# A change to a kernel

A Trainium2 kernel in raw Bass. Each change is traced through the code before it is run; then its result is given, and at the end why.

## The inputs

From the reference program:

~~~python
kernel_name = 'mk_conv_seq_d1_conv_nchw128_3d322e'
~~~

The reference program's inputs, by name, type and shape:

~~~text
x: float32 [32, 128, 56, 56]
L0_conv_w1: float32 [128, 128, 3, 3]
L0_conv_alpha1: float32 [1]
L0_conv_gamma1: float32 [128]
L0_conv_beta1: float32 [128]
L0_conv_w2: float32 [128, 128, 3, 3]
L0_conv_alpha2: float32 [1]
L0_conv_gamma2: float32 [128]
L0_conv_beta2: float32 [128]
~~~

## The kernel

This version passes the check below. Parts that the changes do not touch are left out, as marked.

~~~python
from contextlib import ExitStack
import concourse.bass as bass
import numpy as np
from concourse import mybir
F32 = mybir.dt.float32
F32R = mybir.dt.float32r
BF16 = mybir.dt.bfloat16
ALU = mybir.AluOpType
ACT = mybir.ActivationFunctionType
BN_EPS = 1e-5
Q_MIN, Q_MAX = -4.0, 3.0
ROUND = 12582912.0
SCALE = 24.0
SLOTS = 10
XBUFS = 7
ARENA_XBUFS = 6
KEPT = 4
HALVED = 2
def residual_block(nc, x, w1, alpha1, gamma1, beta1, w2, alpha2, gamma2, beta2, out):
# ... lines 20 to 51 stand in the diff
    oi = out.rearrange("b c h w -> b c (h w)")
    y1_dram = nc.dram_tensor("conv1_spill", (SPILL, C, PIX), F32, kind="Internal").ap()
    y2_dram = nc.dram_tensor("conv2_spill", (SPILL, C, PIX), F32, kind="Internal").ap()
    with ExitStack() as ctx:
        def sb(name, shape, dt):
            return ctx.enter_context(nc.sbuf_tensor(name, shape, dt))
# ... lines 58 to 84 stand in the diff
        alpha = sb("alpha_s", [C, 2], F32)
        alpha_squared = sb("alpha_squared", [C, 2], F32)
# ... lines 87 to 93 stand in the diff
        psum = ctx.enter_context(nc.psum_tensor("conv_psum", [C, 8, 512], F32))
        w_raw = [slots[:, SLOTS - 1, W + k * C * TAPS:W + (k + 1) * C * TAPS] for k in range(2)]
        w_int = [slots[:, SLOTS - 2, W:W + C * SUMS // 2].bitcast(BF16),
                 nc.alloc_sbuf_tensor_at("w2_int", [C, SUMS * C], BF16,
                                         offset=w2_base + PIX * 4 - SUMS * C * 2)[:, :]]
# ... lines 99 to 110 left out
        w_int_ready = [sem("w1_int_ready"), sem("w2_int_ready")]
        transposed = sem("transposed")
        wT_ready = sem("wT_ready")
        x_landed = [sem(f"x_landed{b}") for b in range(2)]
        y1_landed = [sem(f"y1_landed{b}") for b in range(2)]
        y1_stored = [sem(f"y1_stored{b}") for b in range(2)]
# ... lines 117 to 127 stand in the diff
        chunk_done = sem("chunk_done")
        evac_done = sem("evac_done")
        squared = sem("squared")
        totalled = sem("totalled")
        shift_ready = sem("shift_ready")
# ... lines 133 to 135 left out
        res_landed = [sem(f"res_landed{b}") for b in range(XBUFS)]
        y2_landed = [sem(f"y2_landed{b}") for b in range(XBUFS)]
# ... lines 138 to 155 stand in the diff
        def two_of_four(p, r0, first):
            rows = slot(p, r0, r0 + WINO).rearrange("c (r n) -> c r n", n=4 * W)
# ... lines 158 to 162 left out
        def rows_of(ap):
            return ap.rearrange("c (r w) -> c r w", w=W)
        def window(plane, r0, r1):
            at = LEAD + r0 * PITCH
            return plane[:, at:at + (r1 - r0) * PITCH].rearrange("c (r w) -> c r w", w=PITCH)[:, :, 0:W]
        def run_length(rows):
            return (rows * PITCH - 1 + 1) // 2 * 2
        def run(plane, r0, r1, shift):
            at = LEAD + r0 * PITCH + shift
            return plane[:, at:at + run_length(r1 - r0)]
        def bank_run(bank, rows):
            return psum[:, bank, 0:run_length(rows)]
        def bank_rows(bank, rows):
            at = bank * 512 - min(bank, 1)
# ... lines 177 to 188 stand in the diff
            return psum[:, W_BANK[k][h], :].bitcast(BF16)
        def clip_taps(k):
# ... lines 191 to 212 left out
            return out_stored[j % XBUFS], 16 * sum(len(parts_of(i)) for i in range(j % XBUFS, j + 1, XBUFS))
        block = ctx.enter_context(nc.Block())
# ... lines 215 to 221 stand in the diff
            sp.dma_start(w_raw[0], w1.rearrange("o c a b -> o (c a b)")).then_inc(w_landed[0], 16)
            top = (WINO - 1) * W
            sp.dma_start(slot(0, WINO - 1, H), xi[0, :, top:PIX]).then_inc(x0_rest_landed, 16)
            sp.dma_start(slot(0, 0, WINO - 1), xi[0, :, 0:top]).then_inc(x0_top_landed, 16)
            sp.dma_start(slot(1), xi[1]).then_inc(x_landed[1], 16)
# ... lines 227 to 233 stand in the diff
                    sp.wait_ge(w_int_ready[1], 1)
                if old is not None:
                    squared_through(old)
                    sp.wait_ge(y1_stored[b], lot * 16 + 16)
                sp.dma_start(slot(m), dram_image(xi, m)).then_inc(x_landed[b], 16)
            def phase1_store(k, b, lot):
                squared_through(k)
                if not (isinstance(lot, int) and lot == 0):
                    sp.wait_ge(y1_stored[b], lot * 16)
                sp.dma_start(dram_image(y1_dram, k), slot(k)).then_inc(y1_stored[b], 16)
# ... lines 244 to 277 left out
            def load_residual(j):
                sp.dma_start(xbuf[j % XBUFS], xi[FINAL[j][1]]).then_inc(res_landed[j % XBUFS], 16)
# ... lines 280 to 300 stand in the diff
                    sp.wait_ge(added, PARTS_BEFORE[j + 1])
                    load_residual(j + XBUFS)
                if j + TURN < IMAGES and FINAL[j + TURN][2] is not None:
                    load_y2(j + TURN)
            for j in range(IMAGES - XBUFS, IMAGES):
                sp.wait_ge(*stored(j))
        @block.gpsimd
        def _(pool):
            nc.gpsimd.memset(minus_half[:, :], -0.5).then_inc(half_ready, 1)
            nc.gpsimd.memset(ident[:, :], 0.0).then_inc(ident_zeroed, 1)
# ... lines 311 to 332 stand in the diff
        def _(act):
            for k, v in enumerate((gamma1, beta1, gamma2, beta2)):
                act.dma_start(gb[:, k:k + 1], v.rearrange("(c n) -> c n", n=1)).then_inc(small_landed, 16)
            def take(k, h, first, end, plane, scale):
                n = end - first
                nc.scalar.activation(wT[k][:, first:end, :],
                                     w_bank(k, h)[:, plane * C:(plane + n) * C].rearrange("c (t o) -> c t o", o=C),
                                     ACT.Copy, scale=scale).then_inc(wT_ready, 1)
# ... lines 341 to 351 left out
            def take_w2(h):
# ... lines 353 to 356 left out
                if h == 1:
                    take(1, 1, 8, 9, 0, SCALE)
                    take(1, 1, 12, 18, 1, -SCALE / 6)
# ... lines 360 to 400 stand in the diff
                nc.scalar.activation(into, y, ACT.Square,
                                     bias=minus_shift[:, phase:phase + 1],
                                     accum_out=sums[b][:, col:col + 1]).then_inc(squared, 1)
            def relu(m, part):
# ... lines 405 to 488 stand in the diff
                    count = PARTS_BEFORE[j] + n + 1
# ... lines 490 to 495 left out
                    act.dma_start(oi[image][:, r0 * W:r1 * W], z).then_inc(out_stored[j % XBUFS], 16)
        @block.vector
        def _(dve):
            steps = [0]
            def link(ins):
                steps[0] += 1
                ins.then_inc(dve_step, 1)
                dve.wait_ge(dve_step, steps[0])
# ... lines 504 to 513 left out
            def stt(out, in0, scalar, in1):
                return nc.vector.scalar_tensor_tensor(out=out, in0=in0, scalar=scalar, in1=in1,
                                                      op0=ALU.mult, op1=ALU.add)
            def at_least(semaphore, count):
                if not (isinstance(count, int) and count == 0):
                    dve.wait_ge(semaphore, count)
            def q_of(j, n=1):
# ... lines 521 to 611 stand in the diff
                al = alpha[:, phase:phase + 1]
                gm, be = (gb[:, 2 * phase + k:2 * phase + k + 1] for k in range(2))
# ... lines 614 to 622 left out
                nc.vector.tensor_scalar(v, t, BN_EPS, None, ALU.add).then_inc(var_ready, 1)
# ... lines 624 to 626 left out
                dve.wait_ge(var_ready, phase + 1)
                dve.wait_ge(powed, phase + 1)
# ... lines 629 to 631 left out
                nc.vector.tensor_scalar(affine[:, phase, 1:2], minus_mean, affine[:, phase, 0:1], be,
# ... lines 633 to 643 stand in the diff
            integer_taps(0).then_inc(w_int_ready[0], 1)
            lo_direct(0, 0)
            dve.wait_ge(w_int_ready[0], 1)
            for n in range(SUM_OPS - 1):
                link(sum_taps(0, n))
# ... lines 649 to 691 stand in the diff
            for j, (p, _, spilled) in enumerate(FINAL):
# ... lines 693 to 697 left out
                for r0, r1 in parts_of(j):
                    z = slot(p, r0, r1)
                    nc.vector.scalar_tensor_tensor(out=z, in0=z, scalar=affine[:, 1, 0:1],
                                                   in1=xbuf[b][:, r0 * W:r1 * W],
                                                   op0=ALU.mult, op1=ALU.add).then_inc(added, 1)
        @block.tensor
        def _(pe):
            def transpose_lot(k, h):
                first, end = W_LOTS[k][h]
                for t in range(first, end):
# ... lines 708 to 744 stand in the diff
                    for half in range(2):
                        last = nc.tensor.matmul(bank_run(CHUNK_BANK[j], r1 - r0),
                                                w[:, kh * 3 + kw, :],
# ... lines 748 to 790 stand in the diff
    import concourse.bacc as bacc
# ... lines 792 to 794 left out
    for name in _INS:
        a = np.ascontiguousarray(inputs[name])
        arrays[f"in_{name}"] = a
        args.append(nc.dram_tensor(f"in_{name}", a.shape, mybir.dt.from_np(a.dtype), kind="ExternalInput").ap())
# ... lines 799 to 802 left out
~~~

## The check

Each version is built for the chip and then run in the instruction-level simulator with its race detector on. The run must end, and the outputs must be finite and agree with the reference within bounds. A version can fail by a data race, a semaphore race, a deadlock, NaN or inf, wrong values, a read of memory that it has not written, or a refusal by the build. The simulator fills memory that was never written with NaN and refuses most reads of bytes that still belong to an earlier tile.

## Change 1, to the kernel above

~~~diff
--- before.py
+++ after.py
@@ -20,32 +20,38 @@
     IMAGES, C, H, W = x.shape
     TAPS = w1.shape[2] * w1.shape[3]
     PIX = H * W
-    TILES = 9
+    GROUPS = 2
+    G_TILES = 5
+    TILES = GROUPS * G_TILES
     WINO = 4 * TILES
     N = TILES * W
-    CHUNKS = [(36, 43), (43, 50), (50, 56)]
+    CHUNKS = [(40, 48), (48, 56)]
     NC = len(CHUNKS)
     PITCH = W + 1
+    N_RUN = TILES * PITCH
+    N_SIZE = (N_RUN + 7) // 8 * 8
     LEAD = 1
     M = 6
     PAIRS = M // 2
-    M_BANK = range(M)
-    CHUNK_BANK = [6, 7, 6]
+    QUAD = 4
+    M_BANK = [2, 4, 6, 0, 4, 6]
+    CHUNK_BANK = [2, 3]
     D_ROWS = H - WINO + 1
     D_PLANE = LEAD + D_ROWS * PITCH + 1
-    V_PLANE = LEAD + M * TILES * PITCH
+    P_PLANE = (LEAD + 2 * TILES * PITCH + 7) // 8 * 8
+    D_SIZE = (D_PLANE + 7) // 8 * 8
     RELU_PARTS = [(WINO - 1, H), (0, WINO - 1)]
     NR = len(RELU_PARTS)
     SUMS = TAPS + 12
     WEIGHTS = TAPS + 15
     M_WEIGHT = [12, 15, 18, 21, 9, 6]
     NSQ = 3
-    SUM_COLS = 4 + NC
+    SUM_COLS = 4 + NC + 4
     COLS = SUM_COLS + NSQ
     SPILL = IMAGES - SLOTS
     STEPS = 2 * IMAGES
     AHEAD = 3
-    PADS = 2 * 4 + 2
+    PADS = 2 * (2 * PAIRS + 2) + 2
     LSQ_G = float(np.float32(1.0) / np.sqrt(np.float32(float(C * C * TAPS) * Q_MAX)))
     assert C == 128 and CHUNKS[0][0] == WINO and CHUNKS[-1][1] == H and SLOTS % 2 == 0 and SPILL % 2 == 0
     xi = x.rearrange("b c h w -> b c (h w)")
@@ -58,27 +64,33 @@
         def sem(name):
             return ctx.enter_context(nc.semaphore(name))
         slots = sb("slots", [C, SLOTS, W + PIX], F32)
-        AT = [0, PIX, 2 * PIX, 3 * PIX, 4 * PIX, 5 * PIX]
-        TEMPS = 5 * PIX + 2 * ((D_PLANE + 7) // 8 * 8)
-        size = TEMPS + 4 * N
-        assert WEIGHTS * C <= PIX and 6 * TILES * W <= PIX and V_PLANE <= PIX and size >= ARENA_XBUFS * PIX
+        AT_W, AT_D = 0, PIX
+        AT_QP = AT_D + 2 * D_SIZE + 2 * N_SIZE
+        AT_V = AT_QP + 6 * N
+        AT_P = AT_V + M * N
+        TEMPS = AT_P + 2 * PAIRS * P_PLANE
+        XBUF_AT = [AT_W, AT_QP + 6 * N - PIX, AT_V, AT_D, AT_P, TEMPS - PIX]
+        size = TEMPS + 2 * N_SIZE
+        assert WEIGHTS * C <= PIX and AT_D + PIX <= XBUF_AT[1] and 6 * N >= PIX
+        assert AT_P + PIX <= AT_P + 3 * P_PLANE <= TEMPS - PIX
         base = (nc.sbuf_base + 31) // 32 * 32
         sb("plane_arena", [C, size], F32)
         def placed(name, n, dt, start):
             return nc.alloc_sbuf_tensor_at(name, [C, n], dt, offset=base + start * 4)
-        w1T = nc.alloc_sbuf_tensor_at("w1T", [C, WEIGHTS, C], F32R, offset=base + AT[0] * 4)
+        w1T = nc.alloc_sbuf_tensor_at("w1T", [C, WEIGHTS, C], F32R, offset=base + AT_W * 4)
         w2_base = (nc.sbuf_base + 31) // 32 * 32
         sb("w2_arena", [C, PIX], F32)
         wT = [w1T, nc.alloc_sbuf_tensor_at("w2T", [C, WEIGHTS, C], F32R, offset=w2_base)]
-        q_rows = placed("q_rows", 4 * N, F32, AT[1])
-        p_rows = placed("p_rows", 2 * N, F32, AT[1] + 4 * N)
-        v_rows = placed("v_rows", M * N, F32, AT[2])
-        v_plane = [placed(f"v_{part}", V_PLANE, F32R, AT[3 + k]) for k, part in enumerate(("hi", "lo"))]
-        d_plane = [placed(f"d_{part}", D_PLANE, F32R, AT[5] + k * ((D_PLANE + 7) // 8 * 8))
-                   for k, part in enumerate(("hi", "lo"))]
-        m1, m3, d1, s1 = (placed(name, N, F32, TEMPS + k * N) for k, name in enumerate(("m1", "m3", "d1", "s1")))
-        xbuf = [placed(f"xbuf{b}", PIX, F32, b * PIX)[:, :] for b in range(ARENA_XBUFS)]
-        xbuf.insert(5, nc.alloc_sbuf_tensor_at("xbuf_w2", [C, PIX], F32, offset=w2_base)[:, :])
+        q_rows = placed("q_rows", 4 * N, F32, AT_QP)
+        p_rows = placed("p_rows", 2 * N, F32, AT_QP + 4 * N)
+        v_rows = placed("v_rows", M * N, F32, AT_V)
+        v_plane = [[placed(f"v{k}_{part}", P_PLANE, F32R, AT_P + (2 * k + h) * P_PLANE) for k in range(PAIRS)]
+                   for h, part in enumerate(("hi", "lo"))]
+        d_plane = [placed(f"d_{part}", D_PLANE, F32R, AT_D + h * D_SIZE) for h, part in enumerate(("hi", "lo"))]
+        m1, m3 = (placed(name, N_RUN, F32, AT_D + 2 * D_SIZE + k * N_SIZE) for k, name in enumerate(("m1", "m3")))
+        d1, s1 = (placed(name, N_RUN, F32, TEMPS + k * N_SIZE) for k, name in enumerate(("d1", "s1")))
+        xbuf = [placed(f"xbuf{b}", PIX, F32, XBUF_AT[b])[:, :] for b in range(ARENA_XBUFS)]
+        xbuf.append(nc.alloc_sbuf_tensor_at("xbuf_w2", [C, PIX], F32, offset=w2_base)[:, :])
         ident = sb("ident", [C, C], BF16)
         alpha_in = sb("alpha_in", [C, 2], F32)
         gb = sb("gamma_beta", [C, 4], F32)
@@ -87,7 +99,7 @@
         tiny = sb("tiny", [C, 16], F32)
         minus_half = sb("minus_half", [C, 1], F32)
         affine = sb("affine", [C, 2, 2], F32)
-        squares = sb("squares", [C, (H - WINO) * W], BF16)
+        squares = sb("squares", [C, 2 * N], BF16)
         sums = [sb(f"sums{b}", [C, COLS], F32) for b in range(2)]
         totals = sb("totals", [C, 2, COLS], F32)
         minus_shift = sb("minus_shift", [C, 2], F32)
@@ -117,11 +129,14 @@
         y2_stored = [sem(f"y2_stored{b}") for b in range(2)]
         qp_ready = sem("qp_ready")
         v_ready = sem("v_ready")
-        hi_ready = sem("hi_ready")
-        lo_ready = sem("lo_ready")
-        pool_lo_ready = sem("pool_lo_ready")
+        hi_ready = [sem(f"hi{k}_ready") for k in range(PAIRS)]
+        lo_ready = [sem(f"lo{k}_ready") for k in range(PAIRS)]
+        direct_hi_ready = sem("direct_hi_ready")
+        direct_lo_ready = sem("direct_lo_ready")
         relu_ready = sem("relu_ready")
         m_done = sem("m_done")
+        outer_done = sem("outer_done")
+        outer_rows_ready = sem("outer_rows_ready")
         m_copied = sem("m_copied")
         sums_ready = sem("sums_ready")
         rows_ready = sem("rows_ready")
@@ -138,18 +153,17 @@
         added = sem("added")
         final_ready = sem("final_ready")
         out_stored = [sem(f"out_stored{b}") for b in range(XBUFS)]
-        HI = PAIRS + 1
-        LO = 1
-        PLO = 3
         SR = 6
         RR = 4
+        OR = 4
+        OD = 2
         def slot(p, r0=0, r1=H):
             a, b = (r0 + 1) * W, (r1 + 1) * W
             if isinstance(p, int):
                 return slots[:, p % SLOTS, a:b]
             return slots[:, bass.ds(p % SLOTS, 1), a:b].rearrange("c s n -> c (s n)")
         def every_fourth(p, r0):
-            return slot(p, 0, WINO).rearrange("c (r four w) -> c r four w", four=4, w=W)[:, :, r0, :]
+            return slot(p, 0, WINO).rearrange("c (g r four w) -> c g r four w", g=GROUPS, four=4, w=W)[:, :, :, r0, :]
         def outer_two(p):
             rows = slot(p, 0, WINO).rearrange("c (r four w) -> c r four w", four=4, w=W)
             return rows[:, :, 0:4:3, :]
@@ -177,12 +191,22 @@
             flat = psum.rearrange("c b n -> c (b n)")[:, at:at + rows * PITCH]
             col = min(bank, 1)
             return flat.rearrange("c (r w) -> c r w", w=PITCH)[:, :, col:col + W]
+        def group_rows(bank):
+            return psum[:, bank:bank + GROUPS, 0:G_TILES * PITCH].rearrange("c g (r w) -> c g r w", w=PITCH)[:, :, :, 0:W]
+        G_RUN = run_length(G_TILES)
+        def group_runs(bank):
+            return psum[:, bank:bank + GROUPS, 0:G_RUN]
+        def grouped(ap):
+            return ap.rearrange("c (g n) -> c g n", g=GROUPS)[:, :, 0:G_RUN]
+        def rows_in_group(ap, grp):
+            return ap[:, grp * G_TILES * PITCH:(grp + 1) * G_TILES * PITCH].rearrange(
+                "c (r w) -> c r w", w=PITCH)[:, :, 0:W]
         def pair_window(half, k):
-            return window(v_plane[half], 2 * k * TILES, 2 * (k + 1) * TILES)
+            return window(v_plane[half][k], 0, 2 * TILES)
         def pair_rows(k):
             return rows_of(v_rows[:, 2 * k * N:2 * (k + 1) * N])
         W_LOTS = [[(0, 8), (8, 9), (9, 17), (17, SUMS)], [(0, 8), (8, 16), (16, SUMS)]]
-        W_BANK = [[0, 1, 2, 3], [6, 7, 0]]
+        W_BANK = [[0, 1, 4, 5], [2, 3, 0]]
         EXPLICIT = 10
         TAKES = 6
         def w_bank(k, h):
@@ -215,7 +239,7 @@
         @block.sync
         def _(sp):
             def squared_through(g):
-                sp.wait_ge(squared, g * NSQ + NSQ)
+                sp.wait_ge(squared, g * NSQ + (NSQ + 1))
             for k, a in enumerate((alpha1, alpha2)):
                 sp.dma_start(alpha_in[:, k:k + 1], a.rearrange("(a n) -> a n", a=1).to_broadcast([C, 1])
                              ).then_inc(alpha_landed, 16)
@@ -227,7 +251,7 @@
             sp.dma_start(w_raw[1], w2.rearrange("o c a b -> o (c a b)")).then_inc(w_landed[1], 16)
             sp.dma_start(slot(2), xi[2]).then_inc(x_landed[0], 16)
             def phase1_load(m, b, old=None, lot=None):
-                sp.wait_ge(v_ready, (m - 2) * PAIRS + PAIRS)
+                sp.wait_ge(qp_ready, (m - 2) * 2 + 2)
                 if isinstance(m, int) and m == SLOTS - 2:
                     sp.wait_ge(wT_ready, TAKES)
                 if isinstance(m, int) and m == SLOTS - 1:
@@ -280,21 +304,22 @@
             def load_y2(j):
                 sp.wait_ge(*stored(j - TURN))
                 sp.dma_start(slot(FINAL[j][0]), y2_dram[FINAL[j][2]]).then_inc(y2_landed[j % XBUFS], 16)
-            sp.wait_ge(m_done, IMAGES * M + 1)
+            sp.wait_ge(m_done, IMAGES * QUAD + 1)
             load_residual(0)
             sp.wait_ge(v_ready, STEPS * PAIRS)
             load_residual(1)
-            sp.wait_ge(lo_ready, STEPS * LO)
-            sp.wait_ge(pool_lo_ready, STEPS * PLO)
+            for k in range(PAIRS):
+                sp.wait_ge(lo_ready[k], STEPS)
             load_residual(2)
+            sp.wait_ge(chunk_done, STEPS * NC)
+            sp.wait_ge(sums_ready, STEPS * SR - 2)
+            load_residual(3)
+            sp.wait_ge(m_done, STEPS * QUAD)
+            load_residual(4)
             for b in range(2):
                 sp.wait_ge(y2_stored[b], 16 * (SPILL // 2))
-            sp.wait_ge(chunk_done, STEPS * NC)
-            sp.wait_ge(m_done, STEPS * M)
-            load_residual(3)
-            load_residual(4)
+            sp.wait_ge(outer_done, STEPS * OD)
             load_residual(5)
-            sp.wait_ge(sums_ready, STEPS * SR)
             load_residual(6)
             for j in range(IMAGES):
                 if j + XBUFS < IMAGES:
@@ -311,22 +336,26 @@
             pool.wait_ge(ident_zeroed, 1)
             nc.gpsimd.affine_select(out=ident[:, :], in_=ident[:, :], compare_op=ALU.not_equal, fill=1.0, base=0,
                                     pattern=[[-1, C]], channel_multiplier=1).then_inc(ident_ready, 1)
-            for plane in (*v_plane, *d_plane):
+            for plane in (*v_plane[0], *v_plane[1], *d_plane):
                 nc.gpsimd.memset(plane[:, 0:LEAD].bitcast(F32), 0.0).then_inc(pads_ready, 1)
                 rows = (plane.shape[1] - LEAD) // PITCH
                 nc.gpsimd.memset(plane[:, LEAD:LEAD + rows * PITCH].rearrange("c (r w) -> c r w", w=PITCH)
                                  [:, :, W:PITCH].bitcast(F32), 0.0).then_inc(pads_ready, 1)
             for plane in d_plane:
                 nc.gpsimd.memset(plane[:, D_PLANE - 1:D_PLANE].bitcast(F32), 0.0).then_inc(pads_ready, 1)
-            def lo_of_pairs(g):
-                for k in range(PAIRS):
-                    pool.wait_ge(hi_ready, g * HI + (k + 2))
-                    nc.gpsimd.tensor_tensor(pair_window(1, k), pair_rows(k), pair_window(0, k).bitcast(F32),
-                                            ALU.subtract).then_inc(pool_lo_ready, 1)
+            def lo_of_pair(g, k):
+                pool.wait_ge(hi_ready[k], g + 1)
+                nc.gpsimd.tensor_tensor(pair_window(1, k), pair_rows(k), pair_window(0, k).bitcast(F32),
+                                        ALU.subtract).then_inc(lo_ready[k], 1)
             pool.wait_ge(half_ready, 1)
             for k in range(2):
-                with pool.Fori(k * IMAGES, (k + 1) * IMAGES) as g:
-                    lo_of_pairs(g)
+                lo_of_pair(k * IMAGES, 0)
+                lo_of_pair(k * IMAGES, 1)
+                with pool.Fori(k * IMAGES, (k + 1) * IMAGES - 1) as g:
+                    lo_of_pair(g, 2)
+                    lo_of_pair(g + 1, 0)
+                    lo_of_pair(g + 1, 1)
+                lo_of_pair((k + 1) * IMAGES - 1, 2)
                 pool.wait_ge(var_ready, k + 1)
                 nc.gpsimd.tensor_tensor(tiny[:, 1:2], tiny[:, 0:1], minus_half[:, :], ALU.pow).then_inc(powed, 1)
         @block.scalar
@@ -360,41 +389,46 @@
                     take(1, 1, 18, 19, 7, SCALE / 24)
                 if h == 2:
                     take(1, 2, 19, 24, 0, SCALE / 24)
-            def hi_pairs(g, pairs=range(PAIRS)):
-                for k in pairs:
-                    act.wait_ge(v_ready, g * PAIRS + (k + 1))
-                    if not (isinstance(g, int) and g == 0):
-                        act.wait_ge(m_done, g * M + (2 * k + 2 - M))
-                    nc.scalar.copy(pair_window(0, k), pair_rows(k)).then_inc(hi_ready, 1)
+            def hi_pair(g, k):
+                act.wait_ge(v_ready, g * PAIRS + (k + 1))
+                if not (isinstance(g, int) and g == 0):
+                    if k < 2:
+                        act.wait_ge(m_done, g * QUAD + (2 * k + 2 - QUAD))
+                    else:
+                        act.wait_ge(outer_done, g * OD)
+                nc.scalar.copy(pair_window(0, k), pair_rows(k)).then_inc(hi_ready[k], 1)
             def hi_direct(g, p):
                 if not (isinstance(g, int) and g == 0):
                     act.wait_ge(chunk_done, g * NC)
                 nc.scalar.copy(window(d_plane[0], 0, D_ROWS),
-                               rows_of(slot(p + SLOTS, WINO - 1))).then_inc(hi_ready, 1)
+                               rows_of(slot(p + SLOTS, WINO - 1))).then_inc(direct_hi_ready, 1)
             def take_m(g, j):
                 if not (isinstance(g, int) and g == 0):
                     act.wait_ge(sums_ready, g * SR + (2 * j + 2 - SR))
-                act.wait_ge(m_done, g * M + (2 * j + 1))
-                nc.scalar.copy(rows_of((m1, m3)[j][:, :]), bank_rows(M_BANK[2 * j], TILES)).then_inc(m_copied, 1)
+                act.wait_ge(m_done, g * QUAD + (2 * j + 1))
+                nc.scalar.copy(grouped((m1, m3)[j][:, :]), group_runs(M_BANK[2 * j])).then_inc(m_copied, 1)
             def take_chunk(g, p, b, j):
                 r0, r1 = CHUNKS[j]
                 col = 4 + j
                 act.wait_ge(chunk_done, g * NC + (j + 1))
                 nc.scalar.activation(rows_of(slot(p + SLOTS, r0, r1)), bank_rows(CHUNK_BANK[j], r1 - r0), ACT.Identity,
                                      accum_out=sums[b][:, col:col + 1]).then_inc(evac_done, 1)
-            def square(g, p, b, phase, part):
-                if not (isinstance(g, int) and g * NSQ + part == 0):
-                    act.wait_ge(squared, g * NSQ + part)
+            def square(g, p, b, phase, part, last=False):
+                order = (g * NSQ + part - 1 if part else g * NSQ - 1) + (part == 2 and not last) + 1
+                if part == 0 and isinstance(g, int) and g % IMAGES == 0:
+                    order = g * NSQ
+                if not (isinstance(order, int) and order == 0):
+                    act.wait_ge(squared, order)
                 if part == 0:
                     act.wait_ge(evac_done, g * NC + NC)
-                    y, n = slot(p + SLOTS, WINO, H), (H - WINO) * W
+                    y, n = slot(p + 2 * SLOTS, WINO, H), (H - WINO) * W
                     into = squares[:, 0:n]
                 elif part == 1:
-                    act.wait_ge(rows_ready, g * RR + 2)
+                    act.wait_ge(rows_ready, g * RR + RR)
                     y, n = two_of_four(p + SLOTS, 0, 1), 2 * N
                     into = squares[:, 0:n].rearrange("c (r n) -> c r n", n=2 * W)
                 else:
-                    act.wait_ge(rows_ready, g * RR + RR)
+                    act.wait_ge(outer_rows_ready, g * OR + OR)
                     y, n = outer_two(p + SLOTS), 2 * N
                     into = squares[:, 0:n].rearrange("c (r two w) -> c r two w", two=2, w=W)
                 col = SUM_COLS + part
@@ -405,84 +439,90 @@
                 y = slot(m + SPILL, *RELU_PARTS[part])
                 nc.scalar.activation(y, y, ACT.Relu, bias=affine[:, 0, 1:2],
                                      scale=affine[:, 0, 0:1]).then_inc(relu_ready, 1)
-            def step(g, p, b, phase, first=False, second=False, last=False, input_ready=None, relu_next=None):
+            def step(g, p, b, phase, first=False, last=False, input_ready=None, relu_next=None):
+                take_m(g, 0)
+                hi_pair(g, 2)
                 if not last:
-                    input_ready()
-                    hi_direct(g + 1, p + 1)
-                take_chunk(g, p, b, NC - 1)
-                take_m(g, 0)
-                if second:
-                    act.wait_ge(shift_ready, phase + 1)
-                if not first:
-                    square(g - 1, p + (SLOTS - 1), 1 - b, phase, 0)
+                    hi_pair(g + 1, 0)
                 take_m(g, 1)
                 if not first:
-                    square(g - 1, p + (SLOTS - 1), 1 - b, phase, 1)
                     square(g - 1, p + (SLOTS - 1), 1 - b, phase, 2)
                 if not last:
-                    hi_pairs(g + 1)
+                    hi_pair(g + 1, 1)
                 if relu_next is not None:
                     relu_next()
                 if not last:
                     if not first:
                         act.wait_ge(totalled, g)
-                    for j in range(NC - 1):
-                        take_chunk(g + 1, p + 1, 1 - b, j)
-            def finish_phase(g, p, b, phase):
-                for part in range(NSQ):
-                    square(g, p, b, phase, part)
+                    take_chunk(g + 1, p + 1, 1 - b, 0)
+                square(g, p, b, phase, 1)
+                if not last:
+                    take_chunk(g + 1, p + 1, 1 - b, 1)
+                    if input_ready is not None:
+                        input_ready()
+                        hi_direct(g + 2, p + 2)
+                    square(g + 1, p + 1, 1 - b, phase, 0)
+                if last:
+                    square(g, p, b, phase, 2, last=True)
             def phase1(n, b, lot, **kind):
                 def x_ready():
-                    act.wait_ge(x_landed[1 - b], lot * 16 + 16)
+                    act.wait_ge(x_landed[b], lot * 16 + 16)
                 step(n, n, b, 0, input_ready=x_ready, **kind)
             act.wait_ge(x0_rest_landed, 16)
             hi_direct(0, 0)
             take_w1()
-            hi_pairs(0)
-            for j in range(NC - 1):
+            hi_pair(0, 0)
+            hi_pair(0, 1)
+            for j in range(NC):
                 take_chunk(0, 0, 0, j)
-            phase1(0, 0, 0, first=True)
-            phase1(1, 1, 0, second=True)
+            act.wait_ge(x_landed[1], 16)
+            hi_direct(1, 1)
+            act.wait_ge(shift_ready, 1)
+            square(0, 0, 0, 0, 0)
+            phase1(0, 0, 1, first=True)
+            phase1(1, 1, 1)
             with act.Fori(1, (IMAGES - 2) // 2) as i:
                 for b in range(2):
-                    phase1(i * 2 + b, b, i)
-            phase1(IMAGES - 2, 0, (IMAGES - 2) // 2)
+                    phase1(i * 2 + b, b, i + 1 if b == 0 else i + 1)
+            step(IMAGES - 2, IMAGES - 2, 0, 0)
             step(IMAGES - 1, IMAGES - 1, 1, 0, last=True)
-            finish_phase(IMAGES - 1, IMAGES - 1, 1, 0)
             for h in range(3):
                 take_w2(h)
-            def phase2(m, b, first=False, second=False, last=False, landed=None):
+            def phase2(m, b, first=False, last=False, landed=None, more=True):
                 def relu_next():
                     if landed is not None:
                         act.wait_ge(y1_landed[b], landed * 16)
                     for part in range(NR):
                         relu(m + 2, part)
                 def relu_over():
-                    act.wait_ge(relu_ready, m * NR + 2 * NR)
-                step(m + IMAGES, m + SPILL, b, 1, first, second, last, relu_over,
-                     None if isinstance(m, int) and m >= IMAGES - 2 else relu_next)
+                    act.wait_ge(relu_ready, m * NR + 3 * NR)
+                step(m + IMAGES, m + SPILL, b, 1, first, last, relu_over if more else None,
+                     relu_next if more else None)
             act.wait_ge(affine_ready, 1)
             relu(0, 0)
             act.wait_ge(relu_ready, 1)
             hi_direct(IMAGES, SPILL)
             relu(0, 1)
+            hi_pair(IMAGES, 0)
             relu(1, 0)
+            hi_pair(IMAGES, 1)
             relu(1, 1)
-            hi_pairs(IMAGES, (0,))
-            take_chunk(IMAGES, SPILL, 0, 0)
-            hi_pairs(IMAGES, (1, 2))
-            take_chunk(IMAGES, SPILL, 0, 1)
+            for j in range(NC):
+                take_chunk(IMAGES, SPILL, 0, j)
+            act.wait_ge(relu_ready, 2 * NR)
+            hi_direct(IMAGES + 1, SPILL + 1)
+            act.wait_ge(shift_ready, 2)
+            square(IMAGES, SPILL, 0, 1, 0)
             phase2(0, 0, first=True)
-            phase2(1, 1, second=True)
+            phase2(1, 1)
             with act.Fori(1, (SLOTS - 2) // 2) as i:
                 for b in range(2):
                     phase2(i * 2 + b, b)
             with act.Fori((SLOTS - 2) // 2, (IMAGES - 2) // 2) as i:
                 for b in range(2):
                     phase2(i * 2 + b, b, landed=i - ((SLOTS - 2) // 2 - 1))
-            phase2(IMAGES - 2, 0)
-            phase2(IMAGES - 1, 1, last=True)
-            finish_phase(STEPS - 1, SPILL + IMAGES - 1, 1, 1)
+            phase2(IMAGES - 2, 0, more=False)
+            phase2(IMAGES - 1, 1, last=True, more=False)
             act.wait_ge(affine_ready, 2)
             for j, (p, image, _) in enumerate(FINAL):
                 for n, (r0, r1) in enumerate(parts_of(j)):
@@ -521,91 +561,91 @@
                 return q_rows[:, :].rearrange("c (i f) -> c i f", f=4 * W)[:, :, j * W:(j + n) * W]
             def p_of(j):
                 return p_rows[:, :].rearrange("c (i f) -> c i f", f=2 * W)[:, :, j * W:(j + 1) * W]
-            def make_qp(g, p):
+            def make_front(g, p, between=None):
+                v = [rows_of(v_rows[:, k * N:(k + 1) * N]) for k in range(M)]
                 at_least(v_ready, g * PAIRS)
                 stt(q_rows[:, :], slot(p, -1, WINO - 1), -4.0, slot(p, 1, WINO + 1)).then_inc(qp_ready, 1)
+                dve.wait_ge(qp_ready, g * 2 + 1)
+                at_least(lo_ready[0], g)
+                nc.vector.tensor_tensor(v[0], q_of(2), q_of(1), ALU.add)
+                nc.vector.tensor_tensor(v[1], q_of(2), q_of(1), ALU.subtract).then_inc(v_ready, 1)
+                if between is not None:
+                    between()
                 nc.vector.tensor_tensor(p_rows[:, :].rearrange("c (i f) -> c i f", f=2 * W), two_of_four(p, 0, 2),
                                         two_of_four(p, 0, 0), ALU.subtract).then_inc(qp_ready, 1)
-            def make_v(g):
-                v = [rows_of(v_rows[:, k * N:(k + 1) * N]) for k in range(M)]
-                dve.wait_ge(qp_ready, g * 2 + 1)
-                if not (isinstance(g, int) and g == 0):
-                    dve.wait_ge(pool_lo_ready, g * PLO - 2)
-                nc.vector.tensor_tensor(v[0], q_of(2), q_of(1), ALU.add)
-                nc.vector.tensor_tensor(v[1], q_of(2), q_of(1), ALU.subtract).then_inc(v_ready, 1)
                 dve.wait_ge(qp_ready, g * 2 + 2)
-                if not (isinstance(g, int) and g == 0):
-                    dve.wait_ge(pool_lo_ready, g * PLO - 1)
+                at_least(lo_ready[1], g)
                 stt(v[2], p_of(0), 2.0, p_of(1))
                 stt(v[3], p_of(0), -2.0, p_of(1)).then_inc(v_ready, 1)
-                at_least(pool_lo_ready, g * PLO)
+            def make_outer(g):
+                at_least(lo_ready[2], g)
                 both = v_rows[:, 4 * N:6 * N].rearrange("c (two r w) -> c r two w", two=2, w=W)
                 q4 = q_rows[:, :].rearrange("c (i four w) -> c i four w", four=4, w=W)
                 nc.vector.tensor_tensor(both, q4[:, :, 2:4, :], q4[:, :, 0:2, :], ALU.subtract).then_inc(v_ready, 1)
             def lo_direct(g, p):
-                dve.wait_ge(hi_ready, g * HI + 1)
+                dve.wait_ge(direct_hi_ready, g + 1)
                 nc.vector.tensor_tensor(window(d_plane[1], 0, D_ROWS), rows_of(slot(p, WINO - 1)),
                                         window(d_plane[0], 0, D_ROWS).bitcast(F32),
-                                        ALU.subtract).then_inc(lo_ready, 1)
-            m2, m3_bank, m4, m0, m5 = (bank_rows(M_BANK[k], TILES) for k in (1, 2, 3, 4, 5))
+                                        ALU.subtract).then_inc(direct_lo_ready, 1)
+            m2, m3_banks, m4 = (group_runs(M_BANK[k]) for k in (1, 2, 3))
+            d, s = grouped(d1[:, :]), grouped(s1[:, :])
             def first_difference(g):
-                at_least(rows_ready, g * RR)
+                at_least(outer_rows_ready, g * OR)
                 dve.wait_ge(m_copied, g * 2 + 1)
-                dve.wait_ge(m_done, g * M + 2)
-                nc.vector.tensor_tensor(rows_of(d1[:, :]), rows_of(m1[:, :]), m2, ALU.subtract).then_inc(sums_ready, 1)
-                nc.vector.tensor_tensor(rows_of(s1[:, :]), rows_of(m1[:, :]), m2, ALU.add).then_inc(sums_ready, 1)
+                dve.wait_ge(m_done, g * QUAD + 2)
+                nc.vector.tensor_tensor(d, grouped(m1[:, :]), m2, ALU.subtract).then_inc(sums_ready, 1)
+                nc.vector.tensor_tensor(s, grouped(m1[:, :]), m2, ALU.add).then_inc(sums_ready, 1)
             def second_difference(g):
                 dve.wait_ge(m_copied, g * 2 + 2)
-                dve.wait_ge(m_done, g * M + 4)
-                nc.vector.tensor_tensor(m3_bank, rows_of(m3[:, :]), m4, ALU.subtract).then_inc(sums_ready, 1)
-            def second_sum(g):
+                dve.wait_ge(m_done, g * QUAD + 4)
+                nc.vector.tensor_tensor(m3_banks, grouped(m3[:, :]), m4, ALU.subtract).then_inc(sums_ready, 1)
                 dve.wait_ge(sums_ready, g * SR + 3)
-                nc.vector.tensor_tensor(m4, rows_of(m3[:, :]), m4, ALU.add).then_inc(sums_ready, 1)
-            def rows_out(g, p, b):
-                d, s = rows_of(d1[:, :]), rows_of(s1[:, :])
-                d2, s2 = m3_bank, m4
-                def row(r, in0, scalar, in1):
-                    nc.vector.scalar_tensor_tensor(out=every_fourth(p, r), in0=in0, scalar=scalar, in1=in1,
-                                                   op0=ALU.mult, op1=ALU.add,
-                                                   accum_out=sums[b][:, r:r + 1]).then_inc(rows_ready, 1)
-                row(1, d2, 2.0, d)
+                nc.vector.tensor_tensor(m4, grouped(m3[:, :]), m4, ALU.add).then_inc(sums_ready, 1)
+            def row(g, p, b, r, bank, scalar, in1, ready):
+                for grp in range(GROUPS):
+                    col = r + grp * (4 + NC)
+                    in0 = psum[:, bank + grp, 0:G_TILES * PITCH].rearrange("c (r w) -> c r w", w=PITCH)[:, :, 0:W]
+                    nc.vector.scalar_tensor_tensor(out=every_fourth(p, r)[:, grp, :, :], in0=in0, scalar=scalar,
+                                                   in1=rows_in_group(in1, grp), op0=ALU.mult, op1=ALU.add,
+                                                   accum_out=sums[b][:, col:col + 1]).then_inc(ready, 1)
+            def inner_rows(g, p, b):
+                row(g, p, b, 1, M_BANK[2], 2.0, d1, rows_ready)
                 dve.wait_ge(sums_ready, g * SR + 4)
-                row(2, s2, 4.0, s)
-                dve.wait_ge(rows_ready, g * RR + 1)
-                stt(d, d2, 8.0, d).then_inc(sums_ready, 1)
-                dve.wait_ge(rows_ready, g * RR + 2)
-                stt(s, s2, 1.0, s).then_inc(sums_ready, 1)
-                dve.wait_ge(m_done, g * M + 5)
-                dve.wait_ge(sums_ready, g * SR + 6)
-                row(0, m0, 1.0, s)
-                dve.wait_ge(m_done, g * M + M)
-                row(3, m5, 1.0, d)
-            def add_totals(g, b, phase):
-                dve.wait_ge(squared, g * NSQ + NSQ)
+                row(g, p, b, 2, M_BANK[3], 4.0, s1, rows_ready)
+                dve.wait_ge(rows_ready, g * RR + RR)
+                stt(s, m4, 1.0, s).then_inc(sums_ready, 1)
+                stt(d, m3_banks, 8.0, d).then_inc(sums_ready, 1)
+            def outer_row(g, p, b, j):
+                dve.wait_ge(outer_done, g * OD + (j + 1))
+                dve.wait_ge(sums_ready, g * SR + (SR - 1 + j))
+                row(g, p, b, (0, 3)[j], M_BANK[QUAD + j], 1.0, (s1, d1)[j], outer_rows_ready)
+            def add_totals(g, b, phase, last=False):
+                dve.wait_ge(squared, g * NSQ + (NSQ if last else NSQ + 1))
                 at_least(totalled, g)
                 nc.vector.tensor_tensor(totals[:, phase, :], totals[:, phase, :], sums[b][:, :],
                                         ALU.add).then_inc(totalled, 1)
             def find_shift(g, phase):
-                dve.wait_ge(rows_ready, g * RR + RR)
-                link(nc.vector.reduce_sum(tiny[:, 13:14], sums[0][:, 0:4], mybir.AxisListType.X))
-                nc.vector.tensor_scalar(minus_shift[:, phase:phase + 1], tiny[:, 13:14], -1.0 / (WINO * W), None,
+                dve.wait_ge(evac_done, g * NC + NC)
+                link(nc.vector.reduce_sum(tiny[:, 13:14], sums[0][:, 4:4 + NC], mybir.AxisListType.X))
+                nc.vector.tensor_scalar(minus_shift[:, phase:phase + 1], tiny[:, 13:14], -1.0 / ((H - WINO) * W), None,
                                         ALU.mult).then_inc(shift_ready, 1)
-            def step(g, p, b, phase, first=False, input_ready=None):
+            def step(g, p, b, phase, first=False, last=False, input_ready=None):
+                first_difference(g)
+                second_difference(g)
+                inner_rows(g, p, b)
+                if not first and not last:
+                    add_totals(g - 1, 1 - b, phase)
+                if not last:
+                    make_outer(g + 1)
                 if input_ready is not None:
                     input_ready()
-                    make_qp(g + 1, p + 1)
-                    lo_direct(g + 1, p + 1)
-                    make_v(g + 1)
-                first_difference(g)
-                second_difference(g)
-                if not first and input_ready is not None:
+                    make_front(g + 2, p + 2, lambda: outer_row(g, p, b, 0))
+                    lo_direct(g + 2, p + 2)
+                else:
+                    outer_row(g, p, b, 0)
+                outer_row(g, p, b, 1)
+                if last:
                     add_totals(g - 1, 1 - b, phase)
-                second_sum(g)
-                rows_out(g, p, b)
-                if input_ready is None:
-                    add_totals(g - 1, 1 - b, phase)
-                if first:
-                    find_shift(g, phase)
             def batchnorm_affine(phase):
                 dve.wait_ge(totalled, IMAGES * (phase + 1))
                 n = float(IMAGES * PIX)
@@ -633,11 +673,8 @@
                                         ALU.mult, ALU.add).then_inc(affine_ready, 1)
             def phase1(n, b, lot, first=False):
                 def x_ready():
-                    dve.wait_ge(x_landed[1 - b], lot * 16 + 16)
-                step(n, n, b, 0, first, x_ready)
-            def first_planes(g, p):
-                make_qp(g, p)
-                make_v(g)
+                    dve.wait_ge(x_landed[b], lot * 16 + 16)
+                step(n, n, b, 0, first, input_ready=x_ready)
             dve.wait_ge(w_landed[0], 16)
             link(clip_taps(0))
             link(round_taps(0))
@@ -649,43 +686,53 @@
             sum_taps(0, SUM_OPS - 1).then_inc(w_int_ready[0], 1)
             dve.wait_ge(zeros_ready, 2)
             dve.wait_ge(x0_top_landed, 16)
-            first_planes(0, 0)
-            phase1(0, 0, 0, first=True)
+            make_front(0, 0)
+            make_outer(0)
+            dve.wait_ge(x_landed[1], 16)
+            make_front(1, 1)
+            find_shift(0, 0)
+            lo_direct(1, 1)
+            phase1(0, 0, 1, first=True)
             dve.wait_ge(w_landed[1], 16)
             link(clip_taps(1))
-            phase1(1, 1, 0)
+            phase1(1, 1, 1)
             link(round_taps(1))
-            phase1(2, 0, 1)
+            phase1(2, 0, 2)
             integer_taps(1).then_inc(w_int_ready[1], 1)
             dve.wait_ge(w_int_ready[1], 1)
             for n in range(3, EXPLICIT):
-                phase1(n, n % 2, n // 2)
+                phase1(n, n % 2, n // 2 + 1)
                 if n - 3 < SUM_OPS - 1:
                     link(sum_taps(1, n - 3))
                 if n - 3 == SUM_OPS - 1:
                     sum_taps(1, n - 3).then_inc(w_int_ready[1], 1)
             with dve.Fori(EXPLICIT // 2, (IMAGES - 2) // 2) as i:
                 for b in range(2):
-                    phase1(i * 2 + b, b, i)
-            phase1(IMAGES - 2, 0, (IMAGES - 2) // 2)
-            step(IMAGES - 1, IMAGES - 1, 1, 0)
-            add_totals(IMAGES - 1, 1, 0)
+                    phase1(i * 2 + b, b, i + 1)
+            step(IMAGES - 2, IMAGES - 2, 0, 0)
+            step(IMAGES - 1, IMAGES - 1, 1, 0, last=True)
+            add_totals(IMAGES - 1, 1, 0, last=True)
             batchnorm_affine(0)
             def phase2(m, b, first=False):
                 def relu_over():
-                    dve.wait_ge(relu_ready, m * NR + 2 * NR)
-                step(m + IMAGES, m + SPILL, b, 1, first, relu_over)
+                    dve.wait_ge(relu_ready, m * NR + 3 * NR)
+                step(m + IMAGES, m + SPILL, b, 1, first, input_ready=relu_over)
             lo_direct(IMAGES, SPILL)
             dve.wait_ge(relu_ready, NR)
-            first_planes(IMAGES, SPILL)
+            make_front(IMAGES, SPILL)
+            make_outer(IMAGES)
+            dve.wait_ge(relu_ready, 2 * NR)
+            make_front(IMAGES + 1, SPILL + 1)
+            find_shift(IMAGES, 1)
+            lo_direct(IMAGES + 1, SPILL + 1)
             phase2(0, 0, first=True)
             phase2(1, 1)
             with dve.Fori(1, (IMAGES - 2) // 2) as i:
                 for b in range(2):
                     phase2(i * 2 + b, b)
-            phase2(IMAGES - 2, 0)
-            step(STEPS - 1, SPILL + IMAGES - 1, 1, 1)
-            add_totals(STEPS - 1, 1, 1)
+            step(STEPS - 2, SPILL + IMAGES - 2, 0, 1)
+            step(STEPS - 1, SPILL + IMAGES - 1, 1, 1, last=True)
+            add_totals(STEPS - 1, 1, 1, last=True)
             batchnorm_affine(1)
             dve.wait_ge(affine_ready, 2)
             back = [0] * XBUFS
@@ -708,37 +755,44 @@
                     last = nc.tensor.transpose(w_bank(k, h)[:, (t - first) * C:(t - first + 1) * C],
                                                w_int[k][:, t * C:(t + 1) * C], ident[:, :])
                 last.then_inc(transposed, 1)
-            def products(g, w):
-                first_step = isinstance(g, int) and g == 0
-                for k in range(M):
-                    if k == 0:
-                        pe.wait_ge(pool_lo_ready, g * PLO + 1)
-                        if not first_step:
-                            pe.wait_ge(m_copied, g * 2 - 1)
-                    if k == 2:
-                        pe.wait_ge(pool_lo_ready, g * PLO + 2)
-                    if k == 4:
-                        pe.wait_ge(pool_lo_ready, g * PLO + 3)
-                    if not first_step:
-                        if k in (1, 2, 3):
-                            pe.wait_ge(sums_ready, g * SR - (0, 4, 1, 0)[k])
-                        if k in (4, 5):
-                            pe.wait_ge(rows_ready, g * RR - (5 - k))
+            def product(g, w, k):
+                for grp in range(GROUPS):
                     for kw in range(3):
                         for half in range(2):
-                            last = nc.tensor.matmul(bank_run(M_BANK[k], TILES),
+                            r0 = (k % 2) * TILES + grp * G_TILES
+                            last = nc.tensor.matmul(bank_run(M_BANK[k] + grp, G_TILES),
                                                     w[:, M_WEIGHT[k] + kw, :],
-                                                    run(v_plane[half], k * TILES, (k + 1) * TILES, kw - 1),
-                                                    start=(kw == 0 and half == 0), stop=(kw == 2 and half == 1))
-                    last.then_inc(m_done, 1)
+                                                    run(v_plane[half][k // 2], r0, r0 + G_TILES, kw - 1),
+                                                    start=(kw == 0 and half == 0),
+                                                    stop=(kw == 2 and half == 1))
+                return last
+            def inner_products(g, w):
+                first_step = isinstance(g, int) and g == 0
+                for k in range(QUAD):
+                    if k == 0:
+                        pe.wait_ge(lo_ready[0], g + 1)
+                        pe.wait_ge(evac_done, g * NC + NC)
+                    if k == 2:
+                        pe.wait_ge(lo_ready[1], g + 1)
+                    if not first_step:
+                        if k == 1:
+                            pe.wait_ge(outer_rows_ready, g * OR - 2)
+                        if k == 2:
+                            pe.wait_ge(outer_rows_ready, g * OR)
+                        if k == 3:
+                            pe.wait_ge(sums_ready, g * SR)
+                    product(g, w, k).then_inc(m_done, 1)
+            def outer_products(g, w):
+                pe.wait_ge(lo_ready[2], g + 1)
+                for j in range(2):
+                    pe.wait_ge(sums_ready, g * SR + (2, SR)[j])
+                    product(g, w, QUAD + j).then_inc(outer_done, 1)
             taps = sorted(((kh, kw) for kh in range(3) for kw in range(3)), key=lambda t: t != (1, 1))
             def chunk(g, j, w):
                 if j == 0:
-                    pe.wait_ge(lo_ready, g * LO + 1)
-                    if not (isinstance(g, int) and g == 0):
-                        pe.wait_ge(evac_done, g * NC)
-                if j == 2:
-                    pe.wait_ge(evac_done, g * NC + 1)
+                    pe.wait_ge(direct_lo_ready, g + 1)
+                    if not (isinstance(g, int) and g % IMAGES == 0):
+                        pe.wait_ge(m_copied, g * 2 - 1)
                 for n, (kh, kw) in enumerate(taps):
                     r0 = CHUNKS[j][0] + kh - 1
                     r1 = min(H, CHUNKS[j][1] + kh - 1)
@@ -748,43 +802,47 @@
                                                 run(d_plane[half], r0 - WINO + 1, r1 - WINO + 1, kw - 1),
                                                 start=(n == 0 and half == 0), stop=(n == TAPS - 1 and half == 1))
                 last.then_inc(chunk_done, 1)
-            def convolve(g, w, after_chunk=None):
+            def chunks(g, w):
                 for j in range(NC):
                     chunk(g, j, w)
-                    if after_chunk is not None:
-                        after_chunk(j)
-                products(g, w)
-            def rest_of_w1(j):
-                if j == 0:
-                    pe.wait_ge(w_int_ready[0], 2)
-                    transpose_lot(0, 2)
-                    transpose_lot(0, 3)
-                if j == NC - 1:
-                    pe.wait_ge(wT_ready, TAKES)
-            def second_weights():
-                pe.wait_ge(w_int_ready[1], 2)
-                pe.wait_ge(evac_done, IMAGES * NC)
-                pe.wait_ge(m_copied, IMAGES * 2 - 1)
-                for h in range(3):
-                    transpose_lot(1, h)
-                pe.wait_ge(wT_ready, 2 * TAKES)
+            def convolve(g, w):
+                inner_products(g, w)
+                chunks(g + 1, w)
+                outer_products(g, w)
             pe.wait_ge(ident_ready, 1)
             pe.wait_ge(w_int_ready[0], 1)
             transpose_lot(0, 0)
             transpose_lot(0, 1)
             pe.wait_ge(wT_ready, 2)
             pe.wait_ge(pads_ready, PADS)
-            convolve(0, wT[0], rest_of_w1)
+            chunk(0, 0, wT[0])
+            pe.wait_ge(w_int_ready[0], 2)
+            transpose_lot(0, 2)
+            transpose_lot(0, 3)
+            chunk(0, 1, wT[0])
+            pe.wait_ge(wT_ready, TAKES)
+            convolve(0, wT[0])
             convolve(1, wT[0])
-            with pe.Fori(1, IMAGES // 2) as i:
+            with pe.Fori(1, IMAGES // 2 - 1) as i:
                 for b in range(2):
                     convolve(i * 2 + b, wT[0])
-            second_weights()
-            convolve(IMAGES, wT[1])
-            convolve(IMAGES + 1, wT[1])
-            with pe.Fori(IMAGES // 2 + 1, IMAGES) as i:
+            convolve(IMAGES - 2, wT[0])
+            inner_products(IMAGES - 1, wT[0])
+            outer_products(IMAGES - 1, wT[0])
+            pe.wait_ge(w_int_ready[1], 2)
+            pe.wait_ge(m_copied, IMAGES * 2 - 1)
+            transpose_lot(1, 0)
+            transpose_lot(1, 1)
+            pe.wait_ge(sums_ready, IMAGES * SR)
+            transpose_lot(1, 2)
+            pe.wait_ge(wT_ready, 2 * TAKES)
+            chunks(IMAGES, wT[1])
+            with pe.Fori(IMAGES // 2, IMAGES - 1) as i:
                 for b in range(2):
                     convolve(i * 2 + b, wT[1])
+            convolve(STEPS - 2, wT[1])
+            inner_products(STEPS - 1, wT[1])
+            outer_products(STEPS - 1, wT[1])
 _INS = ["x", "L0_conv_w1", "L0_conv_alpha1", "L0_conv_gamma1", "L0_conv_beta1",
         "L0_conv_w2", "L0_conv_alpha2", "L0_conv_gamma2", "L0_conv_beta2"]
 def kernel(**inputs):
~~~

### Trace

1. Hunks in order.
- Constants: two groups of five tiles, WINO 36 to 40, two chunks, `M_BANK = [2, 4, 6, 0, 4, 6]`, `CHUNK_BANK = [2, 3]`, new plane sizes, SUM_COLS and PADS.
- Arena: new offsets, six pair planes, m1/m3/d1/s1 pitched, xbuf moved; `squares` resized.
- Semaphores: hi/lo per pair, `direct_hi_ready`, `direct_lo_ready`, `outer_done`, `outer_rows_ready`.
- Views: `every_fourth`, `group_rows`, `group_runs`, `grouped`, `rows_in_group`; W_BANK.
- SP: `squared` waits become +4, load gate becomes `qp_ready`, tail residual gates change.
- Pool: pads, `lo_of_pair`.
- ACT: `hi_pair`, `take_m`, new wait formula in `square`, new step order and prologue.
- DVE: `make_front`, `make_outer`, grouped sums, rows per group, two steps of lookahead.
- PE: `product`, inner and outer products, chunks one step ahead.

2. Space, with H = W = 56 and PIX = 3136 (56 follows from the last chunk and the assertion; W is taken equal). N = 560, N_SIZE = 576, D_PLANE = 1 + 17*57 + 1 = 971, D_SIZE = 976, P_PLANE = 1144. AT_D = 3136, AT_QP = 6240, AT_V = 9600, AT_P = 12960, TEMPS = 19824, size = 20976, or 83904 bytes. The slots take 127680, the w2 arena 12544, `squares` 2240, `ident` 256 and the small tensors roughly 400, about 227030 bytes. The active size per partition in the Trainium skill's SBUF page is 224 KiB = 229376. The old version needs about 223480, already above 208 KiB, so the 16 KiB scratch is evidently not all withheld here. The total fits under 229376 with about 2.3 KB to spare; `sbuf_base` is not printed. The assertions give 6272 <= 6464, 3360 >= 3136 and 16096 <= 16392 <= 16688. All hold.

3. Do plane reads leave written bytes? A pair plane is written at 0..1140. The last run starts at 1 + 15*57 + 1 = 857 and covers 284, ending at 1140. The direct plane's furthest full run is kh=1, kw=2 of chunk 1: start 515, length 456, end 970, which the last pad memset writes. Pads count 8 planes * 2 + 2 = 18 = PADS. This closes.

4. PSUM. Products 0..3 use banks 2-3, 4-5, 6-7, 0-1; outer products use 4-5 and 6-7; chunks use 2 and 3. Chunk g+1 waits `m_copied` >= 2g+1, so m1 has left 2-3. Outer 0 waits `sums_ready` >= 6g+2, so m2 has been read; outer 1 waits 6g+6, after `stt(d, m3_banks, 8.0, d)`. Product 1 of the next step waits for row 0 (`g * OR - 2`), product 2 for row 3, product 3 for sums 6. Each bank pair is free before it is rewritten.

5. Prologue, by hand. PE runs chunk(0,0) after `direct_lo_ready` 1, then the transposes of lots 2 and 3, then chunk(0,1), then waits `wT_ready`. ACT does `hi_direct(0, 0)`, `take_w1()`, `hi_pair(0, 0)`, `hi_pair(0, 1)` and both chunks, so `evac_done` = 2. DVE `make_front(0, 0)` gives v_ready 2 and `make_outer(0)` gives 3. `make_front(1, 1)` needs `lo_ready[0]` >= 1 and `lo_ready[1]` >= 1, which Pool supplies after those two hi copies. `find_shift(0, 0)` waits `evac_done` 2 and sets `shift_ready` = 1. ACT then runs `square(0, 0, 0, 0, 0)`: `order` is first computed as 0 and then set to `g * NSQ` = 0, so there is no wait. `squared` becomes 1. There is no stall so far.

6. Step 0 on ACT, with `first=True`. `take_m(0, 0)` waits m_done 1. `hi_pair(0, 2)` waits v_ready 3. `hi_pair(1, 0)` waits v_ready 4 and m_done 2. `take_m(0, 1)` waits sums_ready 0*6 + 2 + 2 - 6 only when g is nonzero, so here only m_done 3. Part 2 is skipped for `first`. `hi_pair(1, 1)` waits v_ready 5 and m_done 4. `take_chunk(1, 1, 1, 0)` waits chunk_done 3. PE reaches it, since inner products 0 need `lo_ready` 1 and `evac_done` 2, and chunk(1,0) needs `direct_lo_ready` 2 and `m_copied` 1.

7. Then `square(g, p, b, phase, 1)` at g = 0. The formula is `order = (g * NSQ + part - 1 if part else g * NSQ - 1) + (part == 2 and not last) + 1`, giving (0 + 1 - 1) + 0 + 1 = 1. `squared` is 1, so this passes. `rows_ready` >= 4 is met by two rows times two groups in `inner_rows(0)`. After it `squared` = 2.

8. Next come `take_chunk(1, 1, 1, 1)`, `x_ready` with `x_landed[0]` >= 32 and `hi_direct(2, 2)`. Slot 0 was loaded on separate semaphores and slot 2 on `x_landed[0]`, whose first increment is 16. Is 32 reachable at step 0? The call is `phase1(0, 0, 1, first=True)`, so lot = 1 and the wait is 1*16 + 16 = 32. The second increment on that parity is image 4's load. The SP loop calling `phase1_load` is among left-out lines 244 to 277, and image 4's load itself waits `qp_ready` >= 6, fronts 0..2. DVE's front 2 waits for the same 32 in step 0 under `dve.wait_ge(x_landed[b], lot * 16 + 16)`, so fronts 0..1 alone give `qp_ready` = 4. Is `x_landed[0]` raised elsewhere for slot 0? The printed loads of slot 0 use `x0_rest_landed` and `x0_top_landed`. The old code used `phase1(1, 1, 0)` to await image 2 on `x_landed[0]` with lot 0, target 16, which is image 2's own load. The new lot 1 therefore asks for one load more than the printed increments, unless the left-out lines add one.

9. That point needs care: the old wait for image n+1 from n = 1 was `x_landed[0]` >= 16, met by image 2. For n = 2 it was `x_landed[1]` >= 32, met by images 1 and 3. So lots agree with x_landed[0] = 16 at image 2 and 32 at image 4. The new step 0 wants image 2 and waits for 32. Step 1 wants image 3 on `x_landed[1]` and waits 32, which is right. Image 4's load requires `qp_ready` >= (4-2)*2 + 2 = 6, whose last two increments come after DVE passes the same 32. This is a cycle: DVE step 0 waits for image 4, and SP's load of image 4 waits for front 2, which DVE has not started. The left-out lines 99 to 110 and 244 to 277 cannot change the old passing counts, but an extra increment on slot 0 there would be a way out, so a second test follows.

10. If ACT still passes that wait, it reaches `square(g + 1, p + 1, 1 - b, phase, 0)` at g+1 = 1. The formula gives (1*3 - 1) + 0 + 1 = 3; the reset applies only for g % IMAGES == 0. The squares issued so far are (0,0) and (0,1), so `squared` = 2. The only printed increment is the one in `square`, on this same engine, later in the queue. `act.wait_ge(squared, 3)` waits for the very square that it precedes.

11. Could the order be misread? Positions: (0,0)=1, (0,1)=2, (1,0)=3, (0,2)=4, (1,1)=5, (2,0)=6. Part 1 wants 3g+1 and part 2 wants 3g+3, both one less than their positions. Part 0 has position 3g and wants 3g-1, but the code waits 3g. The SP and DVE constant NSQ+1 fits (g,2) at position 3g+4. So part 0 alone is off by one, and it stops on every schedule.

12. Remaining places. Tail: xbuf[3] reaches 6272, 32 elements into `q_rows`, covered by the earlier `v_ready` wait. xbuf[4] covers planes 0..2, gated by `m_done`. xbuf[5] covers planes 3..5, gated by `outer_done`. Sum columns 0..3, 4..5 and 6..9 are disjoint, squares 10..12. `G_RUN` 284 covers column 283, the last read by `rows_in_group`. No fault was found before step 0.

13. The faults by order met: the `x_landed[0]` >= 32 wait in step 0, on the printed increments, then the self-waiting `squared` >= 3 in the same step, certain without any left-out line. Both leave ACT stopped, with DVE, PE and SP behind it. The forecast is a hang.

Verdict before the run: it deadlocks (chance of passing: 3 in 100).

### Result

The version deadlocked.

~~~text
DeadlockException: Deadlock detected!
simulate(): machine quiescent with 30 timeline(s) still parked — deadlock:
  core 0 I-2135: parked on SemWait { wait: SyncWait { sync_type: semaphore, id: 117, ant_name: Some("x_landed0"), wait_mode: sem_ge_imm, wait_value: Some(32), wait_reg: None }, receive_overhead_ns: 11 }
  core 0 I-3883: parked on SemWait { wait: SyncWait { sync_type: semaphore, id: 138, ant_name: Some("outer_rows_ready"), wait_mode: sem_ge_imm, wait_value: Some(2), wait_reg: None }, receive_overhead_ns: 29 }
  core 0 I-631: parked on SemWait { wait: SyncWait { sync_type: semaphore, id: 129, ant_name: Some("hi2_ready"), wait_mode: sem_ge_reg, wait_value: None, wait_reg: Some("Pool_tmp_628") }, receive_overhead_ns: 35 }
  core 0 I-721: parked on SemWait { wait: SyncWait { sync_type: semaphore, i
~~~

## Trying a fix

Steps 8 and 9 name `x_landed0` stuck at 32, and steps 10 and 11 the `squared` wait hidden behind it. Even steps must wait `lot * 16`, odd ones `lot * 16 + 16`, on ACT and DVE alike. Part 0 must wait `g * NSQ - 1`. The message's tail is cut.

~~~diff
--- before.py
+++ after.py
@@ -415,5 +415,5 @@
                                      accum_out=sums[b][:, col:col + 1]).then_inc(evac_done, 1)
             def square(g, p, b, phase, part, last=False):
-                order = (g * NSQ + part - 1 if part else g * NSQ - 1) + (part == 2 and not last) + 1
+                order = g * NSQ + (-1, 1, 2 if last else 3)[part]
                 if part == 0 and isinstance(g, int) and g % IMAGES == 0:
                     order = g * NSQ
@@ -467,5 +467,5 @@
             def phase1(n, b, lot, **kind):
                 def x_ready():
-                    act.wait_ge(x_landed[b], lot * 16 + 16)
+                    act.wait_ge(x_landed[b], lot * 16 + b * 16)
                 step(n, n, b, 0, input_ready=x_ready, **kind)
             act.wait_ge(x0_rest_landed, 16)
@@ -674,5 +674,5 @@
             def phase1(n, b, lot, first=False):
                 def x_ready():
-                    dve.wait_ge(x_landed[b], lot * 16 + 16)
+                    dve.wait_ge(x_landed[b], lot * 16 + b * 16)
                 step(n, n, b, 0, first, input_ready=x_ready)
             dve.wait_ge(w_landed[0], 16)
~~~

Step n now waits for image n + 2 and no later one: 16 at step 0, 32 at steps 1 and 2. Each square waits for exactly the squares issued before it, including the last part of a phase. No storage or increment changes. The other waits, followed through the steady step and both phase ends, close. The risk is a race or a count in the left-out loads and stores, which the early stop kept from being exercised. Chance of passing: 77 in 100.

The patched version passed the check.

The run confirms both mends together and neither alone; the patched version was not run on a chip. The patch cures the fault: each wait asks only for increments that can come before it, and the two-image lookahead stays, with no part of the change given up. The ScalarE argument `i + 1 if b == 0 else i + 1` still has two equal branches, which is harmless because the wait now adds `b * 16`.

## Why change 1 failed

The deciding rule comes from the code: an increment that sits behind its own wait never comes. The landing wait breaks it through another queue, since the load it counts is itself gated by work behind the wait. The `order` of part 0 breaks it on ScalarE alone. Before the change a phase 1 step asked for the next image only, and the squares ran image by image, so `g * NSQ + part` was the number of squares issued before each one. A chip would hang too, as engines meet only through semaphores.

The trace in hindsight. The forecast was right and by the real cause. Steps 8 and 9 decided it. Step 8 left open an extra increment in the left-out lines; the parked landing wait in the message closes that. Steps 10 and 11 named a second fault, which is real in the code but which the message does not show. The patched version mends both and passed, so no run shows the second one alone. Recounting confirms size 20976, run end 1140, PADS 18 and square positions 3g, 3g+2 and 3g+4 for g >= 1 within a phase, the last part of a phase coming one earlier. The space sum in step 2 rested on an unprinted base and an estimate for small tensors.

To carry over. When a pipeline's lookahead moves from one image to two, recompute each double-buffered landing count for even and odd images separately, and number the reordered increments against every wait that must pass before them, on the same engine or through another queue.
